# A change to a kernel

A Trainium2 kernel in raw Bass. Each change is traced through the code before it is run; then its result is given, and at the end why.

## The inputs

From the reference program:

~~~python
kernel_name = 'mk_xattn_ffn_d1_seqx_r4_0881f4'
~~~

The reference program's inputs, by name, type and shape:

~~~text
x: float32 [4, 512, 512]
ctx_512: float32 [4, 512, 128]
L0_xattn_Wq: float32 [128, 128]
L0_xattn_Wk: float32 [128, 128]
L0_xattn_gamma_raw: float32 []
L0_ffn_router_weight: float32 [16, 512]
L0_ffn_router_bias: float32 [16]
L0_ffn_gate_up_proj: float32 [16, 512, 1024]
L0_ffn_gate_up_proj_bias: float32 [16, 1024]
L0_ffn_down_proj: float32 [16, 512, 512]
L0_ffn_down_proj_bias: float32 [16, 512]
~~~

## The kernel

This version passes the check below. Parts that the changes do not touch are left out, as marked.

~~~python
import concourse.bass as bass
from concourse import mybir
from contextlib import ExitStack
P = 128
NB, N, H = 4, 512, 512
C = 128
HEADS = 4
E, TOP_K, D = 16, 4, 512
RT = N // P
NT = NB * RT
TOKENS = NB * N
HC = H // P
KEEP = max(1, int(N * 0.3))
SIM_SCALE = 1.0 / ((C // HEADS) ** 0.5 * HEADS)
ALPHA, LIMIT = 1.702, 7.0
EPS = 1e-5
NEG = -3.0e38
GAINS = (0.8, 0.7, 0.6, 0.4, 0.3)
PASSES = len(GAINS) + 1
QUANTILE, DENSITY = 0.54, 0.345
AIM = KEEP - 4.5
BIG = 2.0 ** 100
UNROLL = 4
FROZEN = UNROLL
EARLY = NB - 1
TILES = -(-(TOKENS * TOP_K // P + E - 1 + FROZEN) // UNROLL) * UNROLL
SLOTS = E * TOKENS
GU = 2 * D
WIDE = GU + H
TABLE = TILES + 4
LAPS = TILES // UNROLL
SURE = TOKENS * TOP_K // P // UNROLL - 1
FIELDS = {"expert": (0, 4, E - 1), "buffer": (0, 1, 1), "early_0": (4, 1, 1), "early_1": (5, 1, 1),
          "late_0": (6, 1, 1), "late_1": (7, 1, 1), "start": (8, 7, TILES), "bias": (15, 2, 2),
          "buffer_before": (17, 1, 1),
          "slots_1": (0, 9, SLOTS // P), "slots_3": (9, 9, SLOTS // P)}
HALF = HC // 2
BD_ROWS = 64 + E
RAW = (32 * HALF + 16, 32 * HALF)
DIRECT = FROZEN + 1
X_UNIT = 2.0 ** 11
def across_dma(T):
    return T - DIRECT + 1
def xattn_moe_kernel(nc, x, ctx_in, wq, wk, gamma_raw, rw, rb, gup, gupb, dwn, dwnb, out):
# ... lines 45 to 47 left out
    ALU = mybir.AluOpType
    ACT = mybir.ActivationFunctionType
    AX = mybir.AxisListType
# ... lines 51 to 55 left out
    xn_d = nc.dram_tensor("xn_rows", [TOKENS + P, H], fp32, kind="Internal").ap()
    slot_d = nc.dram_tensor("slot_rows", [SLOTS + P, 2], u32, kind="Internal").ap()
    ctx = ExitStack()
    with ctx:
        def sb(name, shape, dt=fp32):
            return ctx.enter_context(nc.sbuf_tensor(name, shape, dt))
        def sem(name):
            return ctx.enter_context(nc.semaphore(name))
        banks = [ctx.enter_context(nc.psum_tensor(f"bank{i}", [P, 512], fp32)) for i in range(2)]
        bank67 = [ctx.enter_context(nc.psum_tensor(f"bank{i}", [P, 512], fp32)) for i in range(2, 4)]
        psG = [ctx.enter_context(nc.psum_tensor(f"gate_up_ps{i}", [P, GU], fp32)) for i in range(2)]
# ... lines 67 to 82 left out
        gslot = sb("gslot", [P, UNROLL, 2], u32)
# ... lines 84 to 93 left out
        def placed(name, shape, offset, dt=fp32):
            n = 4
            for d in shape[1:]:
                n *= d
            free[0] = offset + n
            return nc.alloc_sbuf_tensor_at(name, shape, dt, offset=offset)
        free = [at]
        def tile_sb(name, shape, dt=fp32):
            return placed(name, shape, free[0], dt)
        w = tile_sb("w", [P, 2, 2, HC, WIDE], f32r)
        xg_at = free[0]
        xg = tile_sb("xg", [P, UNROLL, H])
# ... lines 106 to 125 left out
        A = placed("A", [P, RT, N], xh_at)
# ... lines 127 to 182 left out
        before = sb("before", [P, NT + 1, E])
        dense = sb("dense", [P, RT, E])
        dense_s = sb("dense_s", [P, RT, BD_ROWS])
        denseT = sb("denseT", [BD_ROWS, RT * P], f32r)
        pos = sb("pos", [P, RT, E])
        posk = sb("posk", [P, RT, TOP_K])
        near = sb("near", [P, 5])
        turns = sb("turns", [P, 2, E])
        til_i = sb("til_i", [P, E], i32)
        til, cum, room = sb("til", [P, E]), sb("cum", [P, E]), sb("room", [P, E])
        spare = hotv[:].rearrange("p r k e -> p (r k e)")
        past, held = (spare[:, i * 5 * E:(i + 1) * 5 * E].rearrange("p (t e) -> p t e", e=E) for i in range(2))
        which, block_at = sb("which", [P, 5]), sb("block_at", [P, 5])
        move, flag = sb("move", [P, 4]), sb("flag", [P, 8])
        total_i = sb("total_i", [P, 1], i32)
        words = sb("words", [P, 2], i32)
        x16 = sb("x16", [P, 2, 2 * H], fp16)
        xT16 = sb("xT16", [P, 2, 2 * HC, P], fp16)
        S = {}
# ... lines 202 to 212 left out
        gslot_in = [sem(f"gslot_in{k}") for k in range(UNROLL)]
        aslot_in = [sem(f"aslot_in{k}") for k in range(UNROLL)]
        gathered = [sem(f"gathered{k}") for k in range(UNROLL)]
        def known(T, below=1):
            return isinstance(T, int) and T < below
        def word(eng, row, T):
            if known(T, FROZEN) and row == 0:
                return 0
            cell = tile_tab[0:1, row, T:T + 1] if isinstance(T, int) else tile_tab[0:1, row, bass.ds(T, 1)]
            return eng.value_load(cell, min_val=0, max_val=(1 << 24) - 1)
        def field(eng, value, name):
            at_bit, bits, most = FIELDS[name]
            if isinstance(value, int):
                return (value >> at_bit) & ((1 << bits) - 1)
            return nc.s_assert_within(eng.snap((value >> at_bit) & ((1 << bits) - 1)), 0, most,
                                      skip_runtime_bounds_check_because="the table is built within these bounds")
        def final_lap(eng):
            return eng.value_load(laps_tab[0:1, 0:1], min_val=SURE, max_val=LAPS - 1)
        def direct(T):
            return known(T, DIRECT)
        def slot_count(T, k):
            return 16 * ((T - k) // UNROLL + 1) if isinstance(T, int) else 4 * (T - k) + 16
        block = ctx.enter_context(nc.Block())
        @block.sync
        def _(sp):
# ... lines 238 to 240 left out
            sp.dma_start(rw_sb[:], rw).then_inc(S["const_in"], 16)
            sp.dma_start(rb_sb[:], rb.rearrange("(a e) -> a e", a=1).broadcast_to([P, E])).then_inc(S["const_in"], 16)
            sp.dma_start(gam[:, 0:1], gamma_raw.rearrange("(a e) -> a e", a=1).broadcast_to([P, 1])).then_inc(S["const_in"], 16)
            sp.dma_start(ctx_sb[:, RT:NT, :], ctx_v[:, RT:NT, :]).then_inc(S["ctx_rest_in"], 16)
            for b in range(NB):
# ... lines 246 to 252 left out
            sp.dma_start(xn_d[EARLY * N:TOKENS, :].rearrange("(r p) h -> p r h", p=P),
                         zero_rows.unsqueeze(1).broadcast_to([P, RT, H])).then_inc(S["pad_out"], 16)
            def load_half(e, h, bias_at, trio=0, j=0):
                gate_up, down, bias = (gup_v[e], dwn_v[e], gupb[e:e + 1, :]) if isinstance(e, int) else (
# ... lines 257 to 259 left out
                for c in range(HALF * h, HALF * (h + 1)):
# ... lines 261 to 268 left out
                    if c == 0:
                        sp.dma_start(bgu[:, bias_at, :], bias.broadcast_to([P, GU])).then_inc(done, 16)
                        at += 16
            load_half(0, 0, 0)
            load_half(0, 1, 0)
            for b in range(NB):
                rows = slice(b * N, (b + 1) * N)
                if b == EARLY:
                    sp.wait_ge(S["scat"], 16 * RT * TOP_K * EARLY)
                    for k in range(FROZEN):
                        sp.dma_start(gslot[:, k, :], slot_d[k * P:(k + 1) * P, :]).then_inc(gslot_in[k], 16)
                        sp.dma_start(aslot[:, k, :], slot_d[k * P:(k + 1) * P, :]).then_inc(aslot_in[k], 16)
                sp.wait_ge(S["xn2_done"], RT * (b + 1))
                sp.dma_start(xn_d[rows, :].rearrange("(r p) h -> p r h", p=P), xn2[:]).then_inc(S["xn2_out"], 16)
                if b == EARLY:
                    sp.wait_ge(gathered[0], 16)
                    for h in range(2):
                        sp.wait_ge(S["lo_done"], HALF * (h + 1))
                        load_half(1, h, 1)
                sp.wait_ge(S["bo_done"], RT * (b + 1))
                sp.dma_start(out_v[rows, :].rearrange("(r p) h -> p r h", p=P), x_sb[:, b * RT:(b + 1) * RT, :]).then_inc(S["acc_out"], 16)
            sp.wait_ge(S["words_done"], 1)
            for row in range(2):
                sp.dma_start(tile_tab[0:1, row, :], words[0:TABLE, row:row + 1]).then_inc(S["table_in"], 16)
            sp.wait_ge(S["table_in"], 32)
            sp.wait_ge(S["scat"], 16 * RT * TOP_K * NB)
            for T in range(1, UNROLL):
                k = (T + 3) % UNROLL
                sp.wait_ge(gathered[k], 16)
                tile = field(sp, word(sp, 1, T), "slots_3")
                sp.dma_start(gslot[:, k, :], slot_d[bass.ds(tile * P, P), :]).then_inc(gslot_in[k], 16)
            for e in range(2, min(4, E)):
                for h in range(2):
                    sp.wait_ge(S["lo_done"], HC * (e - 1) + HALF * (h + 1))
                    load_half(e, h, e % 3)
            with sp.Fori(1, (E - 1) // 3) as trio:
# ... lines 305 to 310 left out
        def _(pool):
# ... lines 312 to 316 left out
            pool.affine_select(out=ident[:], in_=ident[:], compare_op=ALU.not_equal, fill=1.0, base=0,
                               pattern=[[-1, P]], channel_multiplier=1).then_inc(c, 1)
            pool.affine_select(out=lower[:], in_=lower[:], compare_op=ALU.is_gt, fill=0.0, base=0,
                               pattern=[[1, P]], channel_multiplier=-1).then_inc(c, 1)
            kw = dict(allow_small_or_imprecise_dtypes=True)
            pool.iota(iota_e[:], pattern=[[1, E]], base=0, channel_multiplier=0, **kw).then_inc(c, 1)
            pool.iota(slot0_e[:], pattern=[[TOKENS, E]], base=0, channel_multiplier=0, **kw).then_inc(c, 1)
            pool.iota(token_id[:], pattern=[[P, NT]], base=0, channel_multiplier=1).then_inc(c, 1)
            pool.iota(pad_i, pattern=[[1, (SLOTS + P) // P]], base=0, channel_multiplier=1).then_inc(c, 1)
            pool.iota(near[:], pattern=[[1, 5]], base=-1, channel_multiplier=1, **kw).then_inc(c, 1)
            pool.memset(fill[:], float(P - 1)).then_inc(c, 1)
            pool.memset(turns[:], 0.0).then_inc(c, 1)
            pool.iota(iota8[:], pattern=[[1, 8]], base=0, channel_multiplier=0, **kw).then_inc(c, 1)
            pool.memset(bd_raw[:], 0.0).then_inc(S["zeroed"], 1)
            pool.memset(dense_s[:], 0.0).then_inc(S["zeroed"], 1)
            n = [0]
            def link(ins):
                n[0] += 1
                ins.then_inc(S["pchain"], 1)
                pool.wait_ge(S["pchain"], n[0])
            scattered = [0]
            def scatter(batches, count):
                for k in range(scattered[0], min(scattered[0] + count, batches * RT * TOP_K)):
                    if k == 0:
                        pool.wait_ge(S["pad_out"], 48)
                    if k % (RT * TOP_K) == 0:
                        pool.wait_ge(S["payload_done"], k // (RT * TOP_K) + 1)
                    pool.indirect_dma_start(slot_d, bass.IndirectOffsetOnAxis(slot_i[:, k:k + 1], 0),
                                            payload[:, k, :], None).then_inc(S["scat"], 16)
                    scattered[0] += 1
            pool.wait_ge(S["bd_in"], 48)
# ... lines 348 to 367 left out
            def gather(T, k):
                pool.wait_ge(gslot_in[k], slot_count(T, k))
                if not known(T, UNROLL):
                    if direct(T - UNROLL):
                        pool.wait_ge(S["xT_ps"], T - UNROLL + 1)
                    else:
                        pool.wait_ge(S["x16_low"], across_dma(T - UNROLL))
                pool.sem_inc(S["turn"], 1)
                pool.indirect_dma_start(xg[:, k, :], None, xn_d,
                                        bass.IndirectOffsetOnAxis(gslot[:, k, 0:1], 0)).then_inc(gathered[k], 16)
            def add(T, k):
                pool.wait_ge(S["y_done"], T + 1)
                if not known(T):
                    pool.wait_ge(S["added"], 16 * T)
                pool.sem_inc(S["turn"], 1)
                pool.indirect_dma_start(out_v, bass.IndirectOffsetOnAxis(aslot[:, k, 0:1], 0),
                                        yb[:, k % 2, :], None, bounds_check=TOKENS - 1, oob_is_err=False,
                                        compute_op=ALU.add).then_inc(S["added"], 16)
            def step(T, k):
                gather(T + 3, (k + 3) % UNROLL)
                if not known(T):
                    add(T - 1, (k - 1) % UNROLL)
            for T in range(FROZEN):
                gather(T, T)
            scatter(NB, NT * TOP_K)
            pool.wait_ge(S["xn2_out"], 16 * NB)
            pool.wait_ge(S["acc_out"], 16 * NB)
            for T in range(1, FROZEN):
                gather(T + 3, (T + 3) % UNROLL)
                add(T - 1, T - 1)
            pool.wait_ge(S["table_done"], 1)
            final = final_lap(pool)
            for T in range(FROZEN, UNROLL * SURE):
                step(T, T % UNROLL)
            with pool.Fori(SURE, final + 1) as lap:
                for k in range(UNROLL):
                    step(UNROLL * lap + k, k)
            add(UNROLL * final + (UNROLL - 1), UNROLL - 1)
            pool.wait_ge(S["added"], 16 * UNROLL * final + 16 * UNROLL)
            pool.sem_inc(S["all_added"], 1)
            for k in range(3):
                pool.wait_ge(gathered[k], 16 * final + 32)
            pool.wait_ge(aslot_in[0], 16 * final + 32)
            pool.wait_ge(S["x16_across"], 64 * final + 16 * across_dma(UNROLL + 1))
            pool.sem_inc(S["turn"], 1)
        @block.scalar
        def _(act):
            n = [0]
            def link(ins):
                n[0] += 1
                ins.then_inc(S["achain"], 1)
                act.wait_ge(S["achain"], n[0])
            act.wait_ge(S["const_in"], 80)
            nc.scalar.activation(gam[:, 1:2], gam[:, 0:1], ACT.Sigmoid).then_inc(S["gam_done"], 1)
            def ctx_copy(b):
                act.wait_ge(S["ctxT_ps"], b + 1)
                if b:
                    act.wait_ge(S["k_ps"], b)
                nc.scalar.copy(ctxT[:], ps_q[:]).then_inc(S["ctxT_done"], 1)
            def qk_copy(b):
                if b:
                    act.wait_ge(S["s_ps"], RT * b)
                act.wait_ge(S["q_ps"], b + 1)
                nc.scalar.copy(qT[:], ps_q[:]).then_inc(S["qk_done"], 1)
                act.wait_ge(S["k_ps"], b + 1)
                nc.scalar.copy(kT[:], ps_k[:]).then_inc(S["qk_done"], 1)
            def scores(b, first, end):
                for r in range(first, end):
                    i = RT * b + r
                    act.wait_ge(S["s_ps"], i + 1)
                    if b >= 2:
                        act.wait_ge(S["a_done"], RT * (b - 1))
                    nc.scalar.copy(sim[:, b % 2, r, :], ps_s[i % 2][:]).then_inc(S["s_done"], 1)
            def deviations(b):
                act.wait_ge(S["var1"], b + 1)
                nc.scalar.activation(sd1[:], mv1[:, :, :, 1], ACT.Sqrt, bias=eps_c[:]).then_inc(S["sd1"], 1)
            def search(b):
                act.wait_ge(S["guess_done"], b + 1)
                if b:
                    act.wait_ge(S["counted"], RT * PASSES * b)
                for it in range(PASSES):
                    beside_search(b, it)
                    for r in range(RT):
                        if it and r % 2 == 0:
                            act.wait_ge(S["moved"], 2 * (len(GAINS) * b + it - 1) + r // 2 + 1)
                        nc.scalar.activation(marks[b % 2][:, r, :], sim[:, b % 2, r, :], ACT.Sign, bias=nguess[:, b % 2, r:r + 1],
                                             accum_out=signs[:, b % 2, r:r + 1]).then_inc(S["counted"], 1)
            def gates(b):
                if b:
                    act.wait_ge(S["x1_done"], RT * b)
                    act.wait_ge(S["at_ps"], RT * b)
                else:
                    act.wait_ge(S["pad_out"], 48)
                for r in range(RT):
                    nc.scalar.activation(A[:, r, :], sim[:, b % 2, r, :], ACT.Sigmoid, scale=SIM_SCALE).then_inc(S["sig_done"], 1)
                act.wait_ge(S["aff1"], b + 1)
                for r in range(RT):
                    nc.scalar.activation(x_sb[:, RT * b + r, :], x_sb[:, RT * b + r, :], ACT.Identity,
                                         bias=b1[:, b % 2, r:r + 1], scale=s1[:, b % 2, r:r + 1]).then_inc(S["base_done"], 1)
            def across(b):
                if b:
                    act.wait_ge(S["logit_ps"], b)
                for r in range(RT):
                    act.wait_ge(S["xt_ps"], RT * b + r + 1)
                    nc.scalar.copy(xn2T[:, r, :], ps_t[r % 2]).then_inc(S["xt_done"], 1)
                    if r == 1:
                        act.wait_ge(S["var2"], b + 1)
                        nc.scalar.activation(sd[:], mv[:, :, 1], ACT.Sqrt, bias=eps_c[:]).then_inc(S["sd2"], 1)
            def norm(b):
                act.wait_ge(S["aff2"], b + 1)
                if b:
                    act.wait_ge(S["xn2_out"], 16 * b)
                for r in range(RT):
                    nc.scalar.activation(xn2[:, r, :], x_sb[:, RT * b + r, :], ACT.Identity,
                                         bias=b2[:, r:r + 1], scale=r2[:, r:r + 1]).then_inc(S["xn2_done"], 1)
            def exponentials(b):
                act.wait_ge(S["dl_done"], b + 1)
                nc.scalar.activation(ex[:], dl[:], ACT.Sigmoid).then_inc(S["ex_done"], 1)
                nc.scalar.activation(ex_n[:], dl[:], ACT.Sigmoid, scale=-1.0).then_inc(S["ex_done"], 1)
            def routed(b):
                act.wait_ge(S["scT_ps"], b + 1)
                if b:
                    act.wait_ge(S["bd_ps"], RT * b)
                nc.scalar.copy(denseT[:], ps_scT[b]).then_inc(S["scT_done"], 1)
# ... lines 492 to 515 left out
            for b in range(NB):
# ... lines 517 to 527 left out
                if b == NB - 2:
# ... lines 529 to 532 left out
                    routed(b)
            def load_slots(tile, k, buf, done):
                act.dma_start(buf[:, k, :], slot_d[bass.ds(tile * P, P), :]).then_inc(done[k], 16)
            def high_x(T, k):
                if direct(T):
                    act.wait_ge(S["xT_ps"], T + 1)
                else:
                    act.wait_ge(S["x16_across"], 16 * across_dma(T))
                if not known(T, 2):
                    act.wait_ge(S["gu_ps"], T - 1)
                if direct(T):
                    nc.scalar.copy(xh[:, k % 2, :], ps_x[:]).then_inc(S["xh_done"], 1)
                else:
                    nc.scalar.mul(xh[:, k % 2, :], xT16[:, k % 2, 0:HC, :].rearrange("p c t -> p (c t)"),
                                  1.0 / X_UNIT).then_inc(S["xh_done"], 1)
            def upper_x(T, k):
                act.wait_ge(gathered[k], slot_count(T, k))
                if not direct(T - 2):
                    act.wait_ge(S["x16_across"], 16 * across_dma(T - 2))
                nc.scalar.mul(x16[:, k % 2, 0:H], xg[:, k, :], X_UNIT).then_inc(S["x16_high"], 1)
            def turn_x(T, k):
                act.wait_ge(S["x16_low"], across_dma(T))
                if not direct(T - 2):
                    act.wait_ge(S["xh_done"], T - 1)
                    act.wait_ge(S["xl_done"], T - 1)
                act.sem_inc(S["turn"], 1)
                act.dma_start_transpose(xT16[:, k % 2, :, :], x16[:, k % 2, :]).then_inc(S["x16_across"], 16)
            def high_h(T, k):
                act.wait_ge(S["hT_ps"], T + 1)
                if not known(T, 2):
                    act.wait_ge(S["y_ps"], T)
                nc.scalar.copy(hh[:, k % 2, :], ps_h[:]).then_inc(S["hh_done"], 1)
            def sigmoid(T, k):
                act.wait_ge(S["gc_done"], T + 1)
                if not known(T):
                    act.wait_ge(S["h_done"], T)
                nc.scalar.activation(sg[:], gc[:], ACT.Sigmoid, scale=ALPHA).then_inc(S["sg_done"], 1)
            def scale_y(T, k):
                act.wait_ge(aslot_in[k], slot_count(T, k))
                act.wait_ge(S["y_ps"], T + 2)
                if not known(T, 2):
                    act.wait_ge(S["added"], 16 * (T - 1))
                nc.scalar.mul(yb[:, k % 2, :], ps_y[k % 2][:],
                              aslot[:, k, 1:2].bitcast(fp32)).then_inc(S["y_done"], 1)
            def split_first(h):
                act.wait_ge(S[f"raw_in{h}"], 2 * RAW[h])
                act.wait_ge(S["acc_out"], 16 * NB)
                for c in range(HALF * h, HALF * (h + 1)):
                    nc.scalar.copy(w[:, 1, 0, c, :], raw_w[:, c, :]).then_inc(S["hi_done"], 1)
            def split_high(own, when):
                for h in range(2):
                    with act.If(field(act, own, f"{when}_{h}")):
                        buf = 1 - field(act, own, "buffer")
                        act.wait_ge(S[f"raw_in{h}"], RAW[h] * field(act, own, "expert") + 2 * RAW[h])
                        act.wait_ge(S["y_ps"], field(act, own, "start") + 1)
                        for c in range(HALF * h, HALF * (h + 1)):
                            nc.scalar.copy(w[:, bass.ds(buf, 1), 0, c, :].rearrange("p a d -> p (a d)"),
                                           raw_w[:, c, :]).then_inc(S["hi_done"], 1)
            def step(T, k):
                offs = 0
                if not known(T, FROZEN):
                    own, offs = word(act, 0, T), word(act, 1, T)
                    load_slots(field(act, offs, "slots_3"), (k + 3) % UNROLL, gslot, gslot_in)
                if not direct(T + 2):
                    upper_x(T + 2, (k + 2) % UNROLL)
                if not direct(T + 1):
                    high_x(T + 1, (k + 1) % UNROLL)
                if not known(T):
                    high_h(T - 1, (k - 1) % UNROLL)
                if direct(T + 1):
                    high_x(T + 1, (k + 1) % UNROLL)
                if not direct(T + 2):
                    turn_x(T + 2, (k + 2) % UNROLL)
                if not known(T, FROZEN):
                    split_high(own, "early")
                sigmoid(T, k)
                if not known(T):
                    scale_y(T - 1, (k - 1) % UNROLL)
                if not known(T, FROZEN):
                    split_high(own, "late")
                elif T >= FROZEN - 2:
                    split_first(T - (FROZEN - 2))
                if not known(T, 3):
                    act.wait_ge(S["added"], 16 * (T - 2))
                if known(T, FROZEN) and T == FROZEN - 1:
                    act.wait_ge(S["table_in"], 32)
                    offs = word(act, 1, T)
                if not known(T, FROZEN - 1):
                    load_slots(field(act, offs, "slots_1"), (k + 1) % UNROLL, aslot, aslot_in)
# ... lines 622 to 636 left out
        def _(pe):
            T_ = nc.tensor.transpose
# ... lines 639 to 646 left out
            def ctx_across(b):
                if b:
                    pe.wait_ge(S["qk_done"], 2 * b)
                if b == 1:
                    pe.wait_ge(S["ctx_rest_in"], 16)
                for r in range(RT):
                    last = T_(ps_q[:, r * P:(r + 1) * P], ctx_sb[:, b * RT + r, :], ident[:])
                last.then_inc(S["ctxT_ps"], 1)
            def project(b):
                pe.wait_ge(S["ctxT_done"], b + 1)
                if b == 0:
                    pe.wait_ge(S["wT_done"], 3)
                nc.tensor.matmul(ps_q[:], wqT[:], ctxT[:], start=True, stop=True).then_inc(S["q_ps"], 1)
                nc.tensor.matmul(ps_k[:], wkT[:], ctxT[:], start=True, stop=True).then_inc(S["k_ps"], 1)
            def scores(b, first, end):
                pe.wait_ge(S["qk_done"], 2 * b + 2)
                if b >= 3:
                    pe.wait_ge(S["bo_done"], RT * (b - 2))
                for r in range(first, end):
                    i = RT * b + r
                    if i >= 2:
                        pe.wait_ge(S["s_done"], i - 1)
                    nc.tensor.matmul(ps_s[i % 2][:], qT[:, r * P:(r + 1) * P], kT[:], start=True, stop=True).then_inc(S["s_ps"], 1)
            def router_products(b, r):
                pe.wait_ge(S["xt_done"], RT * b + r + 1)
                for c in range(HC):
                    last = nc.tensor.matmul(ps_logit[:, r * E:(r + 1) * E], xn2T[:, r, c * P:(c + 1) * P],
                                            rwT[:, c * E:(c + 1) * E], start=(c == 0), stop=(c == HC - 1))
                return last
            def count_ok(b):
                pe.wait_ge(S["ok_done"], b + 1)
                nc.tensor.matmul(ps_ok, ones[:], okv[:], start=True, stop=True).then_inc(S["ok_ps"], 1)
            def rank(b):
                pe.wait_ge(S["hot_done"], b + 1)
                if b >= EARLY - 1:
                    nc.tensor.matmul(ps_cnt, ones[:], before[:, (b + 1) * RT, :], start=True, stop=True)
                nc.tensor.matmul(ps_rank, lower[:], onehot[:].rearrange("p r e -> p (r e)"), start=True, stop=False)
                nc.tensor.matmul(ps_rank, ones[:], before[:, b * RT:(b + 1) * RT, :].rearrange("p r e -> p (r e)"),
                                 start=False, stop=True).then_inc(S["rank_ps"], 1)
            def scores_across(b):
                pe.wait_ge(S["dense_split"], b + 1)
                if b == 0:
                    pe.wait_ge(S["bd_split"], 1)
                if b == EARLY:
                    pe.wait_ge(S["s_done"], NT)
                for r in range(RT):
                    last = T_(ps_scT[b][:, r * P:(r + 1) * P], dense_s[:, r, :], ident[:])
                last.then_inc(S["scT_ps"], 1)
            def bias_rows(b):
                pe.wait_ge(S["scT_done"], b + 1)
                pe.wait_ge(S["s_done"], RT * min(b + 3, NB))
                for r in range(RT):
                    if b == EARLY and r == RT - 1:
                        pe.wait_ge(S["cnt_read"], 1)
                    nc.tensor.matmul(ps_bias[b][r], denseT[:, r * P:(r + 1) * P], bd_sb[:], start=True, stop=True).then_inc(S["bd_ps"], 1)
# ... lines 702 to 750 left out
            def tr_x(T, k):
                pe.wait_ge(gathered[k], slot_count(T, k))
                if not known(T):
                    pe.wait_ge(S["xl_done"], T)
                for c in range(HC):
                    last = T_(ps_x[:, c * P:(c + 1) * P], xg[:, k, c * P:(c + 1) * P], ident[:])
                last.then_inc(S["xT_ps"], 1)
            def tr_h(T, k):
                pe.wait_ge(S["h_done"], T + 1)
                if not known(T):
                    pe.wait_ge(S["hl_done"], T)
                for c in range(HC):
                    last = T_(ps_h[:, c * P:(c + 1) * P], hb[:, k % 2, c * P:(c + 1) * P], ident[:])
                last.then_inc(S["hT_ps"], 1)
            def product(out_ps, high, low, buf, cols):
                n_mm = 3 * HC
                m = 0
                for c in range(HC):
                    rows = slice(c * P, (c + 1) * P)
                    for lhs, part in ((high, 0), (high, 1), (low, 0)):
                        last = nc.tensor.matmul(out_ps, lhs[:, rows],
                                                w[:, bass.ds(buf, 1), part, c, cols].rearrange("p a d -> p (a d)"),
                                                start=(m == 0), stop=(m == n_mm - 1))
                        m += 1
                return last
            def gate_up(T, k, half, buf):
                cols = slice(half * 512, (half + 1) * 512)
                last = product(psG[k % 2][:, cols], xh[:, k % 2, :], xl[:, k % 2, :], buf, cols)
                if half:
                    last.then_inc(S["gu_ps"], 1)
            def down(T, k, buf):
                pe.wait_ge(S["hl_done"], T + 1)
                if not known(T, 2):
                    pe.wait_ge(S["y_done"], T - 1)
                product(ps_y[k % 2][:], hh[:, k % 2, :], hl[:, k % 2, :], buf, slice(GU, WIDE)).then_inc(S["y_ps"], 1)
            def step(T, k):
                own = word(pe, 0, T)
                buf, need = field(pe, own, "buffer"), HC * field(pe, own, "expert") + HC
                pe.wait_ge(S["lo_done"], need)
                pe.wait_ge(S["xl_done"], T + 1)
                if not known(T, 2):
                    pe.wait_ge(S["gu_read"], T - 1)
                gate_up(T, k, 0, buf)
                if known(T):
                    scores_across(EARLY)
                else:
                    tr_h(T - 1, (k - 1) % UNROLL)
                if direct(T + 1):
                    tr_x(T + 1, (k + 1) % UNROLL)
                if known(T):
                    bias_rows(EARLY)
                if known(T, 2) and T == 1:
                    pe.wait_ge(S["bo_done"], NT)
                gate_up(T, k, 1, buf)
                if not known(T):
                    down(T - 1, (k - 1) % UNROLL, field(pe, own, "buffer_before"))
# ... lines 807 to 823 left out
        def _(dve):
            n = [0]
            V = nc.vector
            def link(ins):
                n[0] += 1
                ins.then_inc(S["chain"], 1)
                dve.wait_ge(S["chain"], n[0])
            def send(ins):
                n[0] += 1
                ins.then_inc(S["chain"], 1)
            def join():
                dve.wait_ge(S["chain"], n[0])
# ... lines 836 to 845 left out
            V.tensor_copy(payload[:, :, 0].rearrange("p (i k) -> p i k", k=TOP_K),
                          token_id[:].bitcast(u32).unsqueeze(2).broadcast_to([P, NT, TOP_K])).then_inc(S["dve_c"], 1)
            dve.wait_ge(S["wT_ps"], 1)
            V.tensor_copy(wqT[:], ps_k[:, 0:P]).then_inc(S["wT_done"], 1)
# ... lines 850 to 854 left out
            def x_statistics(b):
                dve.wait_ge(x_in[b], 16)
                for r in range(RT):
                    send(V.bn_stats(st1[:, 1, r, :], x_sb[:, b * RT + r, :]))
            def sim_statistics(b):
                for r in range(RT):
                    dve.wait_ge(S["s_done"], RT * b + r + 1)
                    send(V.bn_stats(st1[:, 0, r, :], sim[:, b % 2, r, :]))
                join()
                for w in range(2):
                    for r in range(RT):
                        ins = V.bn_aggr(mv1[:, w, r, :], st1[:, w, r, :])
                        if w == 0 or r < RT - 1:
                            send(ins)
                join()
                ins.then_inc(S["var1"], 1)
            def first_guess(b):
                dve.wait_ge(S["sd1"], b + 1)
                send(V.tensor_scalar(slope[:, b % 2, :], sd1[:, 0, :], 1.0 / (N * DENSITY), None, ALU.mult))
                V.scalar_tensor_tensor(out=nguess[:, b % 2, :], in0=sd1[:, 0, :], scalar=-QUANTILE, in1=mv1[:, 0, :, 0],
                                       op0=ALU.mult, op1=ALU.subtract).then_inc(S["guess_done"], 1)
                link(V.reciprocal(rs[:], sd1[:, 1, :]))
                link(V.tensor_scalar(rs[:], rs[:], gam[:, 3:4], None, ALU.mult))
                link(V.scalar_tensor_tensor(out=b1[:, b % 2, :], in0=mv1[:, 1, :, 0], scalar=-1.0, in1=rs[:],
                                            op0=ALU.mult, op1=ALU.mult))
                V.tensor_scalar(s1[:, b % 2, :], rs[:], 1.0, None, ALU.add).then_inc(S["aff1"], 1)
# ... lines 881 to 919 left out
            def add_bias(b, r):
                dve.wait_ge(S["xn2_done"], RT * b + r + 1)
                dve.wait_ge(S["bd_ps"], RT * b + r + 1)
                V.tensor_tensor(x_sb[:, RT * b + r, :], ps_bias[b][r], x_sb[:, RT * b + r, :], ALU.add).then_inc(S["bo_done"], 1)
            def low_x(T, k):
                if direct(T):
                    dve.wait_ge(S["xh_done"], T + 1)
                    V.tensor_tensor(xl[:, k % 2, :], ps_x[:], xh[:, k % 2, :].bitcast(fp32),
                                    ALU.subtract).then_inc(S["xl_done"], 1)
                else:
                    dve.wait_ge(S["x16_across"], 16 * across_dma(T))
                    dve.wait_ge(S["gu_ps"], T - 1)
                    V.tensor_scalar(xl[:, k % 2, :], xT16[:, k % 2, HC:2 * HC, :].rearrange("p c t -> p (c t)"),
                                    1.0 / X_UNIT, None, ALU.mult).then_inc(S["xl_done"], 1)
            def lower_x(T, k):
                dve.wait_ge(S["x16_high"], across_dma(T))
                V.scalar_tensor_tensor(out=x16[:, k % 2, H:2 * H], in0=xg[:, k, :], scalar=X_UNIT,
                                       in1=x16[:, k % 2, 0:H], op0=ALU.mult, op1=ALU.subtract).then_inc(S["x16_low"], 1)
            def low_h(T, k):
                dve.wait_ge(S["hh_done"], T + 1)
                V.tensor_tensor(hl[:, k % 2, :], ps_h[:], hh[:, k % 2, :].bitcast(fp32),
                                ALU.subtract).then_inc(S["hl_done"], 1)
            def gate(T, k, bias):
                dve.wait_ge(S["gu_ps"], T + 1)
                V.tensor_tensor(gu[:], psG[k % 2][:], bgu[:, bass.ds(bias, 1), :].rearrange("p a d -> p (a d)"),
                                ALU.add).then_inc(S["gu_read"], 1)
                dve.wait_ge(S["gu_read"], T + 1)
                gv = gu[:].rearrange("p (d t) -> p t d", t=2)
                V.tensor_scalar(gc[:], gv[:, 0, :], LIMIT, None, ALU.min).then_inc(S["gc_done"], 1)
                V.tensor_scalar(uc[:], gv[:, 1, :], LIMIT, -LIMIT, ALU.min, ALU.max).then_inc(S["gated"], 1)
                dve.wait_ge(S["gated"], 2 * T + 1)
                dve.wait_ge(S["gc_done"], T + 1)
                V.scalar_tensor_tensor(out=h1[:], in0=uc[:], scalar=1.0, in1=gc[:], op0=ALU.add,
                                       op1=ALU.mult).then_inc(S["gated"], 1)
                dve.wait_ge(S["gated"], 2 * T + 2)
                dve.wait_ge(S["sg_done"], T + 1)
                if not known(T, 2):
                    dve.wait_ge(S["hT_ps"], T - 1)
                V.tensor_tensor(hb[:, k % 2, :], h1[:], sg[:], ALU.mult).then_inc(S["h_done"], 1)
            def split_first(h):
                for c in range(HALF * h, HALF * (h + 1)):
                    dve.wait_ge(S["hi_done"], HC + c + 1)
                    V.tensor_tensor(w[:, 1, 1, c, :], raw_w[:, c, :], w[:, 1, 0, c, :].bitcast(fp32),
                                    ALU.subtract).then_inc(S["lo_done"], 1)
            def split_low(own):
                for h in range(2):
                    early, late = FIELDS[f"early_{h}"][0], FIELDS[f"late_{h}"][0]
                    with dve.If(dve.snap(((own >> early) & 1) + ((own >> late) & 1))):
                        buf = dve.snap(1 - field(dve, own, "buffer"), min_val=0, max_val=1)
                        need = HC * field(dve, own, "expert") + HC
                        for c in range(HALF * h, HALF * (h + 1)):
                            dve.wait_ge(S["hi_done"], need + (c + 1))
                            V.tensor_tensor(w[:, bass.ds(buf, 1), 1, c, :].rearrange("p a d -> p (a d)"), raw_w[:, c, :],
                                            w[:, bass.ds(buf, 1), 0, c, :].rearrange("p a d -> p (a d)").bitcast(fp32),
                                            ALU.subtract).then_inc(S["lo_done"], 1)
            def step(T, k):
                own = word(dve, 0, T)
                if not direct(T + 2):
                    lower_x(T + 2, (k + 2) % UNROLL)
                if not direct(T + 1):
                    low_x(T + 1, (k + 1) % UNROLL)
                if not known(T):
                    low_h(T - 1, (k - 1) % UNROLL)
                if direct(T + 1):
                    low_x(T + 1, (k + 1) % UNROLL)
                gate(T, k, field(dve, own, "bias"))
                if not known(T, FROZEN):
                    split_low(own)
                elif T >= FROZEN - 2:
                    split_first(T - (FROZEN - 2))
            x_statistics(0)
# ... lines 991 to 1008 left out
            for b in range(NB):
                dve.wait_ge(S["sig_done"], RT * (b + 1))
                for r in range(RT):
                    V.scalar_tensor_tensor(out=A[:, r, :], in0=sim[:, b % 2, r, :], scalar=thr[:, r:r + 1],
                                           in1=A[:, r, :], op0=ALU.is_ge, op1=ALU.mult).then_inc(S["a_done"], 1)
                dve.wait_ge(S["a_done"], RT * (b + 1))
                dve.wait_ge(S["base_done"], RT * (b + 1))
# ... lines 1016 to 1050 left out
                link(V.tensor_tensor(b2[:], mv[:, :, 0], r2[:], ALU.mult))
                V.tensor_scalar(b2[:], b2[:], -1.0, None, ALU.mult).then_inc(S["aff2"], 1)
                dve.wait_ge(S["aff2"], b + 1)
                for r in range(RT):
# ... lines 1055 to 1110 left out
                V.tensor_copy(dense_s[:, :, 0:64].rearrange("p r (t e) -> p r t e", t=2)[:, :, :, 0:E].bitcast(f32r),
                              dense[:].unsqueeze(2).broadcast_to([P, RT, 2, E])).then_inc(S["dense_high"], 1)
                dve.wait_ge(S["dense_high"], b + 1)
                V.tensor_tensor(dense_s[:, :, 64:64 + E], dense[:], dense_s[:, :, 0:E], ALU.subtract).then_inc(S["dense_split"], 1)
# ... lines 1115 to 1121 left out
            link(V.tensor_scalar(til[:], til_i[:], 1.0, None, ALU.max))
            link(V.tensor_tensor_scan(cum[:], ones[:, 0:E], til[:], 0.0, ALU.mult, ALU.add))
            send(V.tensor_scalar(room[:], til[:], -1.0, float(TOKENS // P), ALU.mult, ALU.add))
            send(V.scalar_tensor_tensor(out=turns[:, 1, :], in0=til[:], scalar=float(1 << FIELDS["start"][0]),
                                        in1=turns[:, 1, :], op0=ALU.mult, op1=ALU.add))
            send(V.tensor_scalar(total_i[:], cum[:, E - 1:E], -1.0, None, ALU.add))
            link(V.tensor_tensor(past, near[:].unsqueeze(2).broadcast_to([P, 5, E]),
                                 cum[:].unsqueeze(1).broadcast_to([P, 5, E]), ALU.is_ge))
            low_x(1, 1)
            for r in range(RT):
                add_bias(EARLY, r)
            send(V.tensor_reduce(which[:], past, AX.X, ALU.add))
            link(V.tensor_tensor(held, past, room[:].unsqueeze(1).broadcast_to([P, 5, E]), ALU.mult))
            send(V.tensor_reduce(block_at[:], held, AX.X, ALU.add))
            gate(0, 0, 0)
            def table_words():
                link(V.tensor_tensor(held[:, 0:2, :], past[:, 0:2, :], turns[:], ALU.mult))
                send(V.tensor_reduce(flag[:, 0:1], held[:, 0:2, :], AX.XY, ALU.add))
                send(V.tensor_tensor(block_at[:], block_at[:], near[:], ALU.add))
                link(V.tensor_tensor(move[:], which[:, 1:5], which[:, 0:4], ALU.subtract))
                nth, splits, stays, second = flag[:, 1:2], flag[:, 2:3], flag[:, 3:4], flag[:, 4:5]
                last, last_1, last_2 = move[:, 1:2], move[:, 2:3], move[:, 3:4]
                send(V.scalar_tensor_tensor(out=nth, in0=which[:, 1:2], scalar=-float(TOKENS // P), in1=block_at[:, 1:2],
                                            op0=ALU.mult, op1=ALU.add))
                send(V.tensor_tensor(splits, last, last_1, ALU.max))
                link(V.tensor_scalar(stays, last, -1.0, 1.0, ALU.mult, ALU.add))
                send(V.scalar_tensor_tensor(out=splits, in0=splits, scalar=3.0, in1=last_2, op0=ALU.mult, op1=ALU.max))
                send(V.scalar_tensor_tensor(out=second, in0=last_1, scalar=1.0, in1=stays, op0=ALU.add, op1=ALU.mult))
                link(V.tensor_scalar(block_at[:], block_at[:], float(SLOTS // P), None, ALU.min))
                send(V.scalar_tensor_tensor(out=splits, in0=nth, scalar=0.0, in1=splits, op0=ALU.is_equal, op1=ALU.mult))
                send(V.scalar_tensor_tensor(out=second, in0=nth, scalar=1.0, in1=second, op0=ALU.is_equal, op1=ALU.mult))
                send(V.scalar_tensor_tensor(out=stays, in0=nth, scalar=2.0, in1=stays, op0=ALU.is_equal, op1=ALU.mult))
                link(V.scalar_tensor_tensor(out=words[:, 1:2], in0=block_at[:, 4:5], scalar=float(1 << FIELDS["slots_3"][0]),
                                            in1=block_at[:, 2:3], op0=ALU.mult, op1=ALU.add))
                link(V.scalar_tensor_tensor(out=second, in0=stays, scalar=2.0, in1=second, op0=ALU.mult, op1=ALU.add))
                link(V.scalar_tensor_tensor(out=splits, in0=splits, scalar=4.0, in1=second, op0=ALU.mult, op1=ALU.add))
                link(V.scalar_tensor_tensor(out=splits, in0=which[:, 1:2], scalar=float(E - 1), in1=splits,
                                            op0=ALU.is_lt, op1=ALU.mult))
                V.scalar_tensor_tensor(out=words[:, 0:1], in0=splits, scalar=float(1 << FIELDS["early_0"][0]),
                                       in1=flag[:, 0:1], op0=ALU.mult, op1=ALU.add).then_inc(S["words_done"], 1)
                V.tensor_scalar(laps_tab[:], total_i[0:1, :], 2, None, ALU.arith_shift_right).then_inc(S["table_done"], 1)
            table_words()
            step(1, 1)
# ... lines 1165 to 1175 left out
_INS = ["x", "ctx_512", "L0_xattn_Wq", "L0_xattn_Wk", "L0_xattn_gamma_raw", "L0_ffn_router_weight",
        "L0_ffn_router_bias", "L0_ffn_gate_up_proj", "L0_ffn_gate_up_proj_bias", "L0_ffn_down_proj",
        "L0_ffn_down_proj_bias"]
_OUTS = [((4, 512, 512), "float32")]
def kernel(**inputs):
# ... lines 1181 to 1186 left out
    for name in _INS:
        a = _np.ascontiguousarray(_np.atleast_1d(_np.asarray(inputs[name])))
        arrays[f"in_{name}_dram"] = a
        args.append(nc.dram_tensor(f"in_{name}_dram", a.shape, _mybir.dt.from_np(a.dtype), kind="ExternalInput").ap())
    for i, (shape, dtype) in enumerate(_OUTS):
        dt = _mybir.dt.from_np(_np.dtype(dtype))
        args.append(nc.dram_tensor(f"out_{i}_dram", shape, dt, kind="ExternalOutput").ap())
# ... lines 1194 to 1197 left out
~~~

## The check

Each version is built for the chip and then run in the instruction-level simulator with its race detector on. The run must end, and the outputs must be finite and agree with the reference within bounds. A version can fail by a data race, a semaphore race, a deadlock, NaN or inf, wrong values, a read of memory that it has not written, or a refusal by the build. The simulator fills memory that was never written with NaN and refuses most reads of bytes that still belong to an earlier tile. The race detector takes semaphore waits and drains, with what follows from them, as order. Queue order serves between TensorE's matmuls and transposes, except in the row-tile case below; on another engine it does not order a compute instruction's write after an earlier compute instruction's read, whatever the distance. It also counts as data races, when nothing orders them, two engines on one PSUM bank and 32-partition quadrant, reads included; two matmuls from different row tiles of one tiling mode into one bank and quadrant; and two Pool instructions in which different Q7 cores both read or both write the same 16 partitions, the cores being counted from each operand's start partition. A wait on an engine's compute instruction covers its earlier compute instructions. Most reads of SBUF or PSUM bytes last written under another tensor's name are refused, padding included.

## Change 1, to the kernel above

~~~diff
--- before.py
+++ after.py
@@ -33,7 +33,7 @@
 FIELDS = {"expert": (0, 4, E - 1), "buffer": (0, 1, 1), "early_0": (4, 1, 1), "early_1": (5, 1, 1),
           "late_0": (6, 1, 1), "late_1": (7, 1, 1), "start": (8, 7, TILES), "bias": (15, 2, 2),
           "buffer_before": (17, 1, 1),
-          "slots_1": (0, 9, SLOTS // P), "slots_3": (9, 9, SLOTS // P)}
+          "slots_1": (0, 9, SLOTS // P), "slots_4": (9, 9, SLOTS // P)}
 HALF = HC // 2
 BD_ROWS = 64 + E
 RAW = (32 * HALF + 16, 32 * HALF)
@@ -186,13 +186,13 @@
         denseT = sb("denseT", [BD_ROWS, RT * P], f32r)
         pos = sb("pos", [P, RT, E])
         posk = sb("posk", [P, RT, TOP_K])
-        near = sb("near", [P, 5])
+        near = sb("near", [P, 6])
         turns = sb("turns", [P, 2, E])
         til_i = sb("til_i", [P, E], i32)
         til, cum, room = sb("til", [P, E]), sb("cum", [P, E]), sb("room", [P, E])
         spare = hotv[:].rearrange("p r k e -> p (r k e)")
-        past, held = (spare[:, i * 5 * E:(i + 1) * 5 * E].rearrange("p (t e) -> p t e", e=E) for i in range(2))
-        which, block_at = sb("which", [P, 5]), sb("block_at", [P, 5])
+        past, held = (spare[:, i * 6 * E:(i + 1) * 6 * E].rearrange("p (t e) -> p t e", e=E) for i in range(2))
+        which, block_at = sb("which", [P, 6]), sb("block_at", [P, 6])
         move, flag = sb("move", [P, 4]), sb("flag", [P, 8])
         total_i = sb("total_i", [P, 1], i32)
         words = sb("words", [P, 2], i32)
@@ -292,10 +292,10 @@
                 sp.dma_start(tile_tab[0:1, row, :], words[0:TABLE, row:row + 1]).then_inc(S["table_in"], 16)
             sp.wait_ge(S["table_in"], 32)
             sp.wait_ge(S["scat"], 16 * RT * TOP_K * NB)
-            for T in range(1, UNROLL):
-                k = (T + 3) % UNROLL
+            for T in range(UNROLL):
+                k = T
                 sp.wait_ge(gathered[k], 16)
-                tile = field(sp, word(sp, 1, T), "slots_3")
+                tile = field(sp, word(sp, 1, T), "slots_4")
                 sp.dma_start(gslot[:, k, :], slot_d[bass.ds(tile * P, P), :]).then_inc(gslot_in[k], 16)
             for e in range(2, min(4, E)):
                 for h in range(2):
@@ -323,7 +323,7 @@
             pool.iota(slot0_e[:], pattern=[[TOKENS, E]], base=0, channel_multiplier=0, **kw).then_inc(c, 1)
             pool.iota(token_id[:], pattern=[[P, NT]], base=0, channel_multiplier=1).then_inc(c, 1)
             pool.iota(pad_i, pattern=[[1, (SLOTS + P) // P]], base=0, channel_multiplier=1).then_inc(c, 1)
-            pool.iota(near[:], pattern=[[1, 5]], base=-1, channel_multiplier=1, **kw).then_inc(c, 1)
+            pool.iota(near[:], pattern=[[1, 6]], base=-1, channel_multiplier=1, **kw).then_inc(c, 1)
             pool.memset(fill[:], float(P - 1)).then_inc(c, 1)
             pool.memset(turns[:], 0.0).then_inc(c, 1)
             pool.iota(iota8[:], pattern=[[1, 8]], base=0, channel_multiplier=0, **kw).then_inc(c, 1)
@@ -375,6 +375,12 @@
                 pool.sem_inc(S["turn"], 1)
                 pool.indirect_dma_start(xg[:, k, :], None, xn_d,
                                         bass.IndirectOffsetOnAxis(gslot[:, k, 0:1], 0)).then_inc(gathered[k], 16)
+            def upper_x(T, k):
+                pool.wait_ge(gathered[k], slot_count(T, k))
+                if not direct(T - 2):
+                    pool.wait_ge(S["x16_across"], 16 * across_dma(T - 2))
+                pool.sem_inc(S["turn"], 1)
+                pool.tensor_scalar(x16[:, k % 2, 0:H], xg[:, k, :], X_UNIT, None, ALU.mult).then_inc(S["x16_high"], 1)
             def add(T, k):
                 pool.wait_ge(S["y_done"], T + 1)
                 if not known(T):
@@ -385,6 +391,7 @@
                                         compute_op=ALU.add).then_inc(S["added"], 16)
             def step(T, k):
                 gather(T + 3, (k + 3) % UNROLL)
+                upper_x(T + 2, (k + 2) % UNROLL)
                 if not known(T):
                     add(T - 1, (k - 1) % UNROLL)
             for T in range(FROZEN):
@@ -394,6 +401,8 @@
             pool.wait_ge(S["acc_out"], 16 * NB)
             for T in range(1, FROZEN):
                 gather(T + 3, (T + 3) % UNROLL)
+                if not direct(T + 2):
+                    upper_x(T + 2, (T + 2) % UNROLL)
                 add(T - 1, T - 1)
             pool.wait_ge(S["table_done"], 1)
             final = final_lap(pool)
@@ -408,6 +417,7 @@
             for k in range(3):
                 pool.wait_ge(gathered[k], 16 * final + 32)
             pool.wait_ge(aslot_in[0], 16 * final + 32)
+            pool.wait_ge(gslot_in[3], 16 * final + 32)
             pool.wait_ge(S["x16_across"], 64 * final + 16 * across_dma(UNROLL + 1))
             pool.sem_inc(S["turn"], 1)
         @block.scalar
@@ -545,11 +555,6 @@
                 else:
                     nc.scalar.mul(xh[:, k % 2, :], xT16[:, k % 2, 0:HC, :].rearrange("p c t -> p (c t)"),
                                   1.0 / X_UNIT).then_inc(S["xh_done"], 1)
-            def upper_x(T, k):
-                act.wait_ge(gathered[k], slot_count(T, k))
-                if not direct(T - 2):
-                    act.wait_ge(S["x16_across"], 16 * across_dma(T - 2))
-                nc.scalar.mul(x16[:, k % 2, 0:H], xg[:, k, :], X_UNIT).then_inc(S["x16_high"], 1)
             def turn_x(T, k):
                 act.wait_ge(S["x16_low"], across_dma(T))
                 if not direct(T - 2):
@@ -592,19 +597,14 @@
                 offs = 0
                 if not known(T, FROZEN):
                     own, offs = word(act, 0, T), word(act, 1, T)
-                    load_slots(field(act, offs, "slots_3"), (k + 3) % UNROLL, gslot, gslot_in)
-                if not direct(T + 2):
-                    upper_x(T + 2, (k + 2) % UNROLL)
-                if not direct(T + 1):
-                    high_x(T + 1, (k + 1) % UNROLL)
+                    load_slots(field(act, offs, "slots_4"), k, gslot, gslot_in)
                 if not known(T):
                     high_h(T - 1, (k - 1) % UNROLL)
-                if direct(T + 1):
-                    high_x(T + 1, (k + 1) % UNROLL)
+                high_x(T + 1, (k + 1) % UNROLL)
+                if not known(T, FROZEN):
+                    split_high(own, "early")
                 if not direct(T + 2):
                     turn_x(T + 2, (k + 2) % UNROLL)
-                if not known(T, FROZEN):
-                    split_high(own, "early")
                 sigmoid(T, k)
                 if not known(T):
                     scale_y(T - 1, (k - 1) % UNROLL)
@@ -974,14 +974,11 @@
                                             ALU.subtract).then_inc(S["lo_done"], 1)
             def step(T, k):
                 own = word(dve, 0, T)
+                if not known(T):
+                    low_h(T - 1, (k - 1) % UNROLL)
+                low_x(T + 1, (k + 1) % UNROLL)
                 if not direct(T + 2):
                     lower_x(T + 2, (k + 2) % UNROLL)
-                if not direct(T + 1):
-                    low_x(T + 1, (k + 1) % UNROLL)
-                if not known(T):
-                    low_h(T - 1, (k - 1) % UNROLL)
-                if direct(T + 1):
-                    low_x(T + 1, (k + 1) % UNROLL)
                 gate(T, k, field(dve, own, "bias"))
                 if not known(T, FROZEN):
                     split_low(own)
@@ -1125,13 +1122,13 @@
             send(V.scalar_tensor_tensor(out=turns[:, 1, :], in0=til[:], scalar=float(1 << FIELDS["start"][0]),
                                         in1=turns[:, 1, :], op0=ALU.mult, op1=ALU.add))
             send(V.tensor_scalar(total_i[:], cum[:, E - 1:E], -1.0, None, ALU.add))
-            link(V.tensor_tensor(past, near[:].unsqueeze(2).broadcast_to([P, 5, E]),
-                                 cum[:].unsqueeze(1).broadcast_to([P, 5, E]), ALU.is_ge))
+            link(V.tensor_tensor(past, near[:].unsqueeze(2).broadcast_to([P, 6, E]),
+                                 cum[:].unsqueeze(1).broadcast_to([P, 6, E]), ALU.is_ge))
             low_x(1, 1)
             for r in range(RT):
                 add_bias(EARLY, r)
             send(V.tensor_reduce(which[:], past, AX.X, ALU.add))
-            link(V.tensor_tensor(held, past, room[:].unsqueeze(1).broadcast_to([P, 5, E]), ALU.mult))
+            link(V.tensor_tensor(held, past, room[:].unsqueeze(1).broadcast_to([P, 6, E]), ALU.mult))
             send(V.tensor_reduce(block_at[:], held, AX.X, ALU.add))
             gate(0, 0, 0)
             def table_words():
@@ -1151,7 +1148,7 @@
                 send(V.scalar_tensor_tensor(out=splits, in0=nth, scalar=0.0, in1=splits, op0=ALU.is_equal, op1=ALU.mult))
                 send(V.scalar_tensor_tensor(out=second, in0=nth, scalar=1.0, in1=second, op0=ALU.is_equal, op1=ALU.mult))
                 send(V.scalar_tensor_tensor(out=stays, in0=nth, scalar=2.0, in1=stays, op0=ALU.is_equal, op1=ALU.mult))
-                link(V.scalar_tensor_tensor(out=words[:, 1:2], in0=block_at[:, 4:5], scalar=float(1 << FIELDS["slots_3"][0]),
+                link(V.scalar_tensor_tensor(out=words[:, 1:2], in0=block_at[:, 5:6], scalar=float(1 << FIELDS["slots_4"][0]),
                                             in1=block_at[:, 2:3], op0=ALU.mult, op1=ALU.add))
                 link(V.scalar_tensor_tensor(out=second, in0=stays, scalar=2.0, in1=second, op0=ALU.mult, op1=ALU.add))
                 link(V.scalar_tensor_tensor(out=splits, in0=splits, scalar=4.0, in1=second, op0=ALU.mult, op1=ALU.add))
~~~

### Trace

1. The diff, hunk by hunk.
 - `FIELDS`: `slots_3` becomes `slots_4`, same bits (9, 9).
 - `near`, `which`, `block_at` go from 5 to 6 columns; `past`/`held` are views of 6*E inside `hotv`.
 - SP: four `gslot` loads (k=0..3) instead of three.
 - Pool: `near` iota of 6; new `upper_x` (gathered, x16_across, x16_high; reads xg, writes x16), called in the frozen loop and in `step`; new end wait on `gslot_in[3]`.
 - ACT: `upper_x` removed; the `gslot` load goes to slot k; `high_x` follows `high_h`; early `split_high` precedes `turn_x`.
 - DVE step: low_h, low_x, lower_x, gate.
 - DVE table: shapes of 6, and `block_at[:, 5:6]` feeds words.

2. Table contents. `near[p,j] = p+j-1`, so column 1 is tile p, column 2 is p+1 (`slots_1`) and column 5 is p+4. `move` still uses `which[:, 1:5]` and `[:, 0:4]`, and `nth` still uses column 1. `SLOTS//P` is 256. For a tile at or past the total, `block_at` is T + 16*16 - total, at least 256, clipped by `ALU.min` to 256: the padding block of `slot_d`, which has SLOTS+P rows. The largest word of slots (row 1) is 256*512+256 = 131328, below 2^24. Columns agree with the new name.

3. `hotv` capacity. Its rearranged width is RT*TOP_K*E = 256 floats, and 2*6*16 = 192 fit. Could newly covered bytes 160..191 still be in use by an earlier DVE read? `link(V.tensor_tensor_scan(cum...))` waits before `past` is written, and that covers earlier DVE instructions. `held` follows `link` on `past`. The `hotv` lines are left out, so readers on other engines cannot be listed. Growth is 4 bytes each on three small tensors; no space sum is needed.

4. SP first loads. For T=0..3, `sp.wait_ge(gathered[k], 16)` closes the read of `gslot[:, k]` by gather(T), then tile T+4 is loaded, raising `gslot_in[k]` to 32. `word(sp, 1, T)` with T=0 loads from the table, as the constant 0 needs `row == 0`; `table_in` >= 32 was waited. Pool gather(4) needs slot_count(4,0) = 32, and gather(7) needs slot_count(7,3) = 32. Both are supplied.

5. ACT `load_slots(..., k, gslot, ...)` at step T brings tile T+4 into the slot of tile T. With ACT's `gathered` wait gone, what shows that gather(T) has finished reading `gslot[:, k, 0:1]`?
 - T=4: ACT step 3 ran high_x(4), direct, waiting xT_ps >= 5. PE tr_x(4) waited gathered[0] >= 32.
 - T=5: turn_x(5) at ACT step 3 waited x16_low >= 1. DVE lower_x(5) waited x16_high >= 1, and Pool upper_x(5) waited gathered[1] >= 32.
 - T=60: turn_x(60) at step 58 gives the same chain.
 The same chains place each ACT increment of `gslot_in[k]` after Pool's wait for the previous value, SP's included. Closed for both the bytes and the semaphore.

6. Pool `upper_x` operands. xg is fp32 in SBUF, x16 is fp16 in SBUF, and both start at partition 0. The Trainium skill's PSUM page bars GpSimd from PSUM; none is touched here. All Pool cores keep their own 16 partitions.

7. Ordering of x16. `upper_x(T)` writes x16[k%2, 0:H]; the last reader was the transpose of T-2.
 - T=5 and T=6: `direct(T - 2)` is true (3, 4 < 5), and each half of the buffer is fresh.
 - T=7: x16_across >= 16*across_dma(5) = 16.
 DVE's lower_x(T) writes H:2H after x16_high(T), so it inherits that wait. Its read of xg inherits Pool's gathered wait. A smaller value of x16_across could be met by mixed DMAs only with two in flight. In ACT step T, `high_x(T+1)` waits out that DMA before `turn_x(T+2)` issues; at T=3 none is earlier, and step 4 waits 16 before the second. One is in flight.

8. Reuse of xg. gather(T) overwrites tile T-4. gather(7) and gather(8) wait xT_ps >= 4 and 5. gather(9) waits x16_low >= 1, meaning DVE finished with tile 5, and DVE had waited Pool's own upper_x(5). So a Pool read followed by a Pool-issued DMA write is ordered by the semaphore, not by queue order. Closed by `pool.wait_ge(S["x16_low"], across_dma(T - UNROLL))`.

9. Does putting upper_x on the Pool queue, behind `add`, close a cycle? upper_x(T+2) at Pool step T sits behind add(T-2), which needs y_done >= T-1, from scale_y(T-2) in ACT step T-1. That needs down(T-2) in PE step T-1, hence low_h(T-2) at the head of DVE step T-1. DVE step T's lower_x(T+2) therefore waits on work of step T-1 only. gather(T+3) needs the ACT load at step T-1, that step's first act.
 Frozen trip: DVE step 3's lower_x(5) waits for Pool trip 3, behind add(1), needing y_done >= 2 from ACT step 2. No return edge.

10. Early `split_high` before `turn_x`: its wait `y_ps >= start + 1` asks for down(start-1), no later than down(T-1) (`scale_y` uses T+2 for tile T, so the count has an offset of one). PE step T reaches down(T-1) needing xl_done >= T+1 from DVE step T-1, tr_h, and hl_done >= T. DVE now runs low_h(T-1) first, and ACT has run high_h(T-1) before the split. Neither turn_x(T+2) nor lower_x(T+2) is needed by PE step T. `raw_in` depends on SP, which waits lo_done from earlier DVE steps; load_half is partly left out. No cycle in what is printed.

11. DVE order. low_x(T+1), not direct, waits x16_across from ACT step T-1 and gu_ps >= T from PE step T-1. In the direct case xh_done comes from ACT's high_x, which depends on PE tr_x and not on the split. low_x still precedes gate(T). xT16 reuse stays under xh_done and xl_done in turn_x: turn_x(7) needs 6, met by high_x(6) in ACT step 5 and low_x(5) in DVE step 4.

12. Last lap F, last tile 4F+3. Gathers reach 4F+6, so gathered[0..2] end at 16F+32, as waited. ACT's last gslot load is tile 4F+7 in slot 3, F+2 loads in all, 16F+32: the new end wait. Transposes reach 4F+5, across_dma = 4F+1, and the wait is 64F+16. In the Fori, slot_count for T=4*lap+4, k=0 gives 16*lap+32, right. No DMA is left unwaited.

13. Weighing. No fault was met. Left-out lines of ACT and DVE after `step` could call the moved helper, but nothing printed needs that. The riskiest new access is ACT's overwrite of `gslot[:, k, :]` without its own gathered wait; `act.wait_ge(S["x16_low"], across_dma(T))` in `turn_x`, two steps earlier, closes it through DVE and Pool. The version is expected to pass.

Verdict before the run: it passes the check (chance of passing: 88 in 100).

### Result

The version failed with a data race.

~~~text
RaceCondition: Single-core race (core 0)
READ(xh_51) without proper synchronization with prior op WRITE(xh_51) which is Activation instruction #230, but this READ is only synchronized with Activation instructions through #229.
Prior Instruction I-2498 : ACT Activation wait:S[gu_ps]>=4 out=[dt.float32r@xh_51_set+512:[[1024, 128], [1, 512]]] in=[dt.float16@xT16_set+1024:[[2048, 128], [1, 512]], 0, 0.00048828125, 0] func=ActivationFunctionType.Identity  update:S[xh_done]++1
Current Instruction I-17168 :  PE Matmult out=[dt.float32@gate_up_ps1_set:[[1024, 128], [1, 512]]] in=[dt.float32r@w_49_set:R[PE_tmp_17166][[24576, 128], [1, 512]], dt.float32r@xh_51_set+512:[[1024, 128], [1, 128]]] start_tensor_calc=True stop_tensor_calc=False tile_size=(128, 128) tile_position=(0, 0) 
~~~

## Trying a fix

The read is PE's first matmul of gate_up(5): psG[1], xh[:, 1, :]. The write is ACT's high_x(5); its `gu_ps` >= 4 is T - 1. PE step 5 waits `xl_done` >= 6, but non-direct low_x(5) waits only `x16_across` and `gu_ps`, not `xh_done`. Before the change, high_x(5) preceded high_h(3) in ACT step 4, so hh_done >= 4, low_h(3) and down(3)'s hl_done >= 4 in PE step 4 covered it. Moving `high_x(T + 1, (k + 1) % UNROLL)` behind high_h puts it one ACT instruction past that chain, matching #229 against #230. Every tile from 5 on has the gap. PE has to wait for high_x(T) itself. A wait in PE's step serves the reader without delaying low_x and keeps the new order of high_h and high_x.

~~~diff
--- before.py
+++ after.py
@@ -789,4 +789,5 @@
                 pe.wait_ge(S["lo_done"], need)
                 pe.wait_ge(S["xl_done"], T + 1)
+                pe.wait_ge(S["xh_done"], T + 1)
                 if not known(T, 2):
                     pe.wait_ge(S["gu_read"], T - 1)
~~~

high_x adds one to xh_done per tile, so T + 1 covers high_x(T) before either half of gate_up(T). Direct tiles already had this through low_x. high_x(T) runs in ACT step T - 1 behind high_h(T - 2), which needs tr_h(T - 2) from PE step T - 1, so no cycle appears. Increments are ACT's own, in order, and no bytes are added. The remaining risk is another order that ACT's old sequence or its removed gathered wait supplied, perhaps in left-out lines. Chance of passing: 86 in 100.

The patched version passed the check.

The run confirms that ordering PE behind `high_x` removes the reported race and that no other fault stops the check; the patched version was not run on a chip. The patch cures the fault and keeps the whole change. For direct tiles the wait repeats what `low_x` already gives. An `xh_done` wait in the `else` branch of `low_x` would also serve. The try's "Every tile from 5 on has the gap" is too wide. Where the tile before is its expert's only one, the next expert's weights are split late in that ACT step, behind `high_x`, and PE's `lo_done` wait then covers the write of `xh`.

## Why change 1 failed

The rule comes from the check: a wait on an engine's compute instruction covers its earlier compute instructions, not later ones. Before the change, `high_x` came ahead of `high_h` on ACT, so a wait that rested on the latter also covered the write of `xh`.

A chip could be harmed (not run). The Trainium skill's architecture page says engines run in parallel and unsynchronised access to the same memory is a hazard. PE could multiply tile 3's old `xh`.

The trace in hindsight. No step checked the PE read of `xh`. Step 1 noted that `high_x` now follows `high_h`. Steps 10 and 11 then tested the new orders only for cycles, DVE order and `xT16` reuse. Step 10 used "needing xl_done >= T+1" as PE's requirement without asking whether it stands for `xh`. Step 13's "No fault was met" followed from that gap, which the patched version closes with one wait in PE's `step`.

Step 11 also has a wrong tile: `xh_done` >= 6 for `turn_x(7)` is reached by `high_x(5)` in ACT step 4, not by `high_x(6)` in step 5. Its conclusion about `xT16` still stands. Step 3 has a wrong unit: its "bytes 160..191" of `hotv` are fp32 elements.

To carry over. When two instructions on one engine swap places, list the consumers of each output and check whether one was covered only by a wait on the instruction that used to come later. Here the `hl_done` wait no longer vouched for `xh`, and `xl_done` of a tile that is not direct never had.
